# A change to a kernel

A Trainium2 kernel in Tile for eight cores. Each change is traced through the code before it is run; then its result is given, and at the end why.

## The inputs

From the reference program:

~~~python
kernel_name = 'mk_cond_seq_d2_seqx_r4_c5be8f'
~~~

The reference program's inputs, by name, type and shape, before any split over the cores:

~~~text
x: bfloat16 [64, 64, 256]
cond_256: bfloat16 [64, 64]
L0_cond_norm_w: bfloat16 [256, 64]
L0_cond_up_w: bfloat16 [2048, 256]
L0_cond_down_w: bfloat16 [256, 1024]
L1_cond_Wd: bfloat16 [128, 256]
L1_cond_bd: bfloat16 [128]
L1_cond_Wu: bfloat16 [256, 128]
L1_cond_bu: bfloat16 [256]
L1_cond_Wdd: bfloat16 [32768, 64]
L1_cond_bdd: bfloat16 [32768]
L1_cond_Wdu: bfloat16 [32768, 64]
L1_cond_bdu: bfloat16 [32768]
~~~

## The kernel

This version passes the check below.

~~~python
import concourse.bass as bass
import concourse.tile as tile
from concourse import mybir
from concourse.libnrt import PhysicalAddress, get_dma_mask_from_physical, logical_to_physical_core_id
from concourse.masks import make_identity
AF = mybir.ActivationFunctionType
ALU = mybir.AluOpType
AX = mybir.AxisListType
BF = mybir.dt.bfloat16
F16 = mybir.dt.float16
F32 = mybir.dt.float32
ALL = ("core_a", "core_b", "hbm")
GROUPS = [list(range(8))]
def input_shard_spec():
    return {
        "x": (ALL, None, None),
        "L0_cond_down_w": (None, ALL),
        "L1_cond_Wd": (ALL, None),
        "L1_cond_Wu": (ALL, None),
        "L1_cond_Wdd": (ALL, None),
        "L1_cond_bdd": (ALL,),
        "L1_cond_Wdu": (ALL, None),
        "L1_cond_bdu": (ALL,),
    }
def kernel(tc: tile.TileContext, ins: dict, outs: list) -> None:
    nc = tc.nc
    x = ins["x"]
    cond = ins["cond_256"]
    norm_w = ins["L0_cond_norm_w"]
    up_w = ins["L0_cond_up_w"]
    down_w = ins["L0_cond_down_w"]
    Wd, bd = ins["L1_cond_Wd"], ins["L1_cond_bd"]
    Wu, bu = ins["L1_cond_Wu"], ins["L1_cond_bu"]
    Wdd, bdd = ins["L1_cond_Wdd"], ins["L1_cond_bdd"]
    Wdu, bdu = ins["L1_cond_Wdu"], ins["L1_cond_bdu"]
    out = outs[0]
    E = mybir.EngineType
    with (
        tc.sbuf_pool(name="const", bufs=1) as cp,
        tc.sbuf_pool(name="work", bufs=2) as wp,
        tc.psum_pool(name="ps", bufs=2) as pp,
        tc.manual_schedule(engines={E.PE, E.Activation, E.DVE, E.Pool, E.SP}),
    ):
        asum = cp.tile([128, 1], F32, name="asum")
        asums = cp.tile([128, 8, 1], F32, name="asums")
        dnS = cp.tile([128, 256], BF, name="dnS")
        wdT = cp.tile([128, 8, 256], BF, name="wdT")
        gsrc = [cp.tile([128, 8, 256], BF, name=f"gsrc{w}") for w in range(2)]
        grecv = [cp.tile([128, 8, 256], BF, name=f"grecv{w}") for w in range(2)]
        fin = [cp.tile([128, 256], BF, name=f"fin{t}") for t in range(4)]
        every = [cp.tile([128, 8, 256], BF, name=f"every{t}") for t in range(4)]
        up_sb = [[cp.tile([128, 4, 256], BF, name=f"up_sb{hf}{g}") for g in range(2)] for hf in range(2)]
        upT = [[cp.tile([128, 2, 512], BF, name=f"upT{hf}{g}") for g in range(2)] for hf in range(2)]
        dn_sb = cp.tile([128, 2, 128], BF, name="dn_sb")
        cond2 = cp.tile([64, 2, 64], BF, name="cond2")
        wdd = cp.tile([128, 32, 64], BF, name="wdd")
        x_sb = cp.tile([128, 4, 256], BF, name="x_sb")
        nw = cp.tile([128, 2, 64], BF, name="nw")
        wdu = cp.tile([128, 32, 64], BF, name="wdu")
        wd_n = cp.tile([16, 256], BF, name="wd_n")
        bdd_n = cp.tile([16, 256], BF, name="bdd_n")
        wu_n = cp.tile([32, 128], BF, name="wu_n")
        bdu_n = cp.tile([32, 128], BF, name="bdu_n")
        bd_sb = cp.tile([128, 1], BF, name="bd_sb")
        bu_sb = cp.tile([128, 256], BF, name="bu_sb")
        idb = cp.tile([128, 128], BF, name="idb")
        idf = cp.tile([128, 128], F32, name="idf")
        idh = cp.tile([128, 128], F16, name="idh")
        cTs = cp.tile([128, 64], BF, name="cTs")
        cTu = cp.tile([128, 64], BF, name="cTu")
        ones = cp.tile([128, 128], F32, name="ones")
        mhalf = cp.tile([128, 4], F32, name="mhalf")
        warm = cp.tile([128, 8], F32, name="warm")
        wz = cp.tile([128, 512], BF, name="wz")
        nc.vector.memset(warm[:], 0.0)
        nc.vector.memset(wz[:], 0.0)
        nc.vector.memset(ones[:], 1.0)
        def up_load(hf, g):
            r0 = (1024 if g == 0 else 0) + hf * 512
            nc.sync.dma_start(out=up_sb[hf][g][:], in_=up_w[r0:r0 + 512, :].rearrange("(j p) d -> p j d", p=128))
        up_load(0, 0)
        nc.scalar.dma_start(out=cond2[:], in_=cond[:, :].rearrange("b (o h) -> b o h", o=1).broadcast_to([64, 2, 64]))
        nc.sync.dma_start(out=x_sb[:], in_=x[:, :, :].rearrange("b s d -> (b s) d").rearrange("(t p) d -> p t d", p=128))
        nc.scalar.dma_start(out=nw[:], in_=norm_w[:, :].rearrange("(t p) h -> p t h", p=128))
        nc.scalar.activation(out=warm[:], in_=warm[:], func=AF.Gelu)
        up_load(0, 1)
        nc.sync.dma_start(out=dn_sb[:], in_=down_w[:, :].rearrange("(t p) f -> p t f", p=128))
        up_load(1, 0)
        up_load(1, 1)
        pid = nc.vector.partition_id()
        wps = pp.tile([128, 512], F32, name="wps", tag="gp")
        for i in range(5):
            nc.tensor.matmul(wps[:], lhsT=wz[:, 0:128], rhs=wz[:], start=True, stop=True)
        with tc.collective(
            replica_groups=GROUPS, sems=8,
            shared_outs=[asums[:], wdT[:], grecv[0][:], grecv[1][:]] + [e[:] for e in every],
        ) as cc:
            def gather(i, dst, src):
                cc.remote_dma_broadcast_einops(dst[:], src[:], remote_sem=cc.sems[i], repeat="R p f -> S p R f")
                cc.wait_inc(cc.sems[i], 16, acquire=[dst[:]])
            make_identity(nc, idb[:])
            nc.gpsimd.dma_start(out=bdd_n[:], in_=bdd[:].rearrange("(n d) -> n d", d=256))
            nc.gpsimd.dma_start(out=wd_n[:], in_=Wd[:, :])
            nc.gpsimd.dma_start(out=bdu_n[:], in_=bdu[:].rearrange("(d n) -> d n", n=128))
            nc.gpsimd.dma_start(out=wu_n[:], in_=Wu[:, :])
            nc.gpsimd.dma_start(out=bd_sb[:], in_=bd[:].rearrange("(p o) -> p o", o=1))
            nc.gpsimd.dma_start(out=bu_sb[:], in_=bu[:].rearrange("(o d) -> o d", o=1).broadcast_to([128, 256]))
            nc.gpsimd.memset(mhalf[:], -0.5)
            nc.vector.tensor_copy(out=idh[:], in_=idb[:])
            nc.vector.tensor_copy(out=idf[:], in_=idb[:])
            ups = {}
            def up_t(hf, g):
                ups[hf, g] = tp = pp.tile([128, 2, 4, 128], BF, name="tpu", tag="tr")
                for k in range(2):
                    for j in range(4):
                        nc.tensor.transpose(tp[:, k, j, :], up_sb[hf][g][:, j, k * 128:(k + 1) * 128], idb[:])
            def up_c(hf, g, copy):
                copy(out=upT[hf][g][:], in_=ups[hf, g][:].rearrange("p k j f -> p k (j f)"))
            hT = cp.tile([128, 2, 512], BF, name="hT")
            sc = cp.tile([128, 2, 8], F32, name="sc")
            xps = {}
            def x_t(tt):
                xps[tt] = xp = pp.tile([128, 2, 4, 64], BF, name="xp", tag="vp")
                for dt in range(2):
                    for u in range(2):
                        nc.tensor.transpose(xp[:, dt, 2 * u:2 * u + 2, :].rearrange("p b s -> p (b s)"), x_sb[:, tt * 2 + u, dt * 128:(dt + 1) * 128], idb[:])
            def x_c(tt):
                for dt in range(2):
                    nc.vector.tensor_tensor(
                        out=hT[:, dt, tt * 256:(tt + 1) * 256].rearrange("p (b s) -> p b s", b=4),
                        in0=xps[tt][:, dt, :, :],
                        in1=sc[:, dt, tt * 4:(tt + 1) * 4].rearrange("p (b o) -> p b o", o=1).broadcast_to([128, 4, 64]),
                        op=ALU.mult)
            wT = [cp.tile([128, 2048], BF, name=f"wT{w}") for w in range(2)]
            bases = [cp.tile([128, 32], F32, name=f"base{w}") for w in range(2)]
            base_n = cp.tile([16, 256], F32, name="base_n")
            base_un = cp.tile([32, 128], F32, name="base_un")
            bps, gts, mps, mts = {}, {}, {}, {}
            def base_pool(w):
                dst, bias, wgt = ((base_n, bdd_n, wd_n), (base_un, bdu_n, wu_n))[w]
                nc.gpsimd.tensor_scalar(out=dst[:], in0=bias[:], scalar1=0.1, scalar2=0.0, op0=ALU.mult, op1=ALU.add)
                nc.gpsimd.tensor_tensor(out=dst[:], in0=dst[:], in1=wgt[:], op=ALU.add)
            def base_t(w):
                if w == 0:
                    base_nv = base_n[:].rearrange("n (p t) -> n t p", t=2)
                    bps[0] = pp.tile([128, 2, 16], F32, name="bpd", tag="mm")
                    for t in range(2):
                        nc.tensor.transpose(bps[0][:, t, :], base_nv[:, t, :], idf[:16, :16])
                else:
                    bps[1] = pp.tile([128, 32], F32, name="bpu", tag="mm")
                    nc.tensor.transpose(bps[1][:], base_un[:], idf[:32, :32])
            def base_c(w):
                if w == 0:
                    nc.vector.tensor_copy(out=bases[0][:].rearrange("p (n t) -> p n t", t=2), in_=bps[0][:].rearrange("p t n -> p n t"))
                else:
                    nc.vector.tensor_copy(out=bases[1][:], in_=bps[1][:])
            def gen_t(w, g):
                src = wdd if w == 0 else wdu
                gts[w, g] = tp = pp.tile([128, 8, 128], BF, name="tp", tag="tr")
                for i in range(8):
                    e = g * 8 + i
                    nc.tensor.transpose(tp[:, i, :], src[:, 2 * e:2 * e + 2, :].rearrange("p s h -> p (s h)"), idb[:])
            def gen_tc(w, g, copy):
                tp = gts[w, g]
                if w == 0:
                    copy(out=wT[0][:].rearrange("q (p j) -> q j p", j=16)[:, g * 8:(g + 1) * 8, :], in_=tp[:])
                else:
                    copy(out=wT[1][:, g * 1024:(g + 1) * 1024], in_=tp[:].rearrange("q i p -> q (i p)"))
            def gen_m(w, m):
                mps[w, m] = mp = [pp.tile([128, 8, 64], F32, name="mp", tag="mm") for s in range(2)]
                for i in range(8):
                    e = m * 8 + i
                    for s in range(2):
                        nc.tensor.matmul(mp[s][:, i, :], lhsT=wT[w][s * 64:(s + 1) * 64, e * 128:(e + 1) * 128], rhs=cTs[s * 64:(s + 1) * 64, :], start=True, stop=True)
            def gen_o(w, m, s):
                ks = slice(m * 16 + s, (m + 1) * 16, 2)
                if w == 0:
                    o4 = gsrc[0][:].rearrange("p s (k b) -> p k s b", b=8)[:, ks]
                else:
                    o4 = gsrc[1][:].rearrange("p s (b k) -> p k s b", k=32)[:, ks]
                return o4, bases[w][:, ks].rearrange("p (k s b) -> p k s b", s=1, b=1).broadcast_to([128, 8, 8, 8])
            def gen_a(w, m, s):
                mts[w, m, s] = gt = wp.tile([128, 512], BF, name="gt", tag="gt", bufs=4)
                nc.scalar.copy(out=gt[:], in_=mps[w, m][s][:].rearrange("p k c -> p (k c)"))
            def gen_p(w, m, s):
                o4, bs = gen_o(w, m, s)
                nc.gpsimd.tensor_tensor(out=o4, in0=mts[w, m, s][:].rearrange("p (k s b) -> p k s b", s=8, b=8), in1=bs, op=ALU.add)
            def gen_v(w, m, s):
                o4, bs = gen_o(w, m, s)
                nc.vector.tensor_tensor(out=o4, in0=mps[w, m][s][:].rearrange("p k (s b) -> p k s b", b=8), in1=bs, op=ALU.add)
            def gen_x(w):
                cc.remote_dma_broadcast_einops(grecv[w][:], gsrc[w][:], remote_sem=cc.sems[2 + w], rearrange="R p S f -> S p R f")
                cc.wait_inc(cc.sems[2 + w], 16, acquire=[grecv[w][:]])
            hs, qqs, dqs, x1s, x1bs, qTs, x1Ts, gps, vps, gls, m_, s_, tps, dps, xtps, nps, dTs, upps = ({} for _ in range(18))
            e0 = cp.tile([128, 4], F32, name="e0")
            rm = cp.tile([128, 4], F32, name="rm")
            mw = cp.tile([128, 1], F32, name="mw")
            ss = cp.tile([128, 4], F32, name="ss")
            ms = cp.tile([128, 4], F32, name="ms")
            r = cp.tile([128, 4], F32, name="r")
            def UG(t, hf):
                gps[t, hf] = gp = pp.tile([128, 512], F32, name="gp", tag="gp")
                for k in range(2):
                    nc.tensor.matmul(gp[:], lhsT=hT[:, k, t * 128:(t + 1) * 128], rhs=upT[hf][0][:, k, :], start=(k == 0), stop=(k == 1))
            def UV(t, hf):
                vps[t, hf] = vp = pp.tile([128, 512], F32, name="vp", tag="vp")
                for k in range(2):
                    nc.tensor.matmul(vp[:], lhsT=hT[:, k, t * 128:(t + 1) * 128], rhs=upT[hf][1][:, k, :], start=(k == 0), stop=(k == 1))
            def G(t, hf):
                gls[t, hf] = gl = wp.tile([128, 512], BF, name="gl", tag="gl", bufs=3)
                nc.scalar.activation(out=gl[:], in_=gps[t, hf][:], func=AF.Gelu, scale=r[:, t:t + 1])
            def H(t, hf):
                if hf == 0:
                    hs[t] = wp.tile([128, 1026], BF, name="h", tag="h", bufs=4)
                nc.vector.tensor_tensor(out=hs[t][:, hf * 512:(hf + 1) * 512], in0=vps[t, hf][:], in1=gls[t, hf][:], op=ALU.mult)
            def R(t, hf):
                if hf == 0:
                    nc.vector.tensor_reduce(out=hs[t][:, 1024:1025], in_=hs[t][:, 0:512], axis=AX.X, op=ALU.max, apply_absolute_value=True)
                    return
                am = wp.tile([128, 1], F32, name="am", tag="am")
                nc.vector.tensor_reduce(out=am[:], in_=hs[t][:, 512:1025], axis=AX.X, op=ALU.max, apply_absolute_value=True)
                m_[t] = wp.tile([128, 1], F32, name="m", tag="m", bufs=4)
                nc.vector.tensor_scalar(out=m_[t][:], in0=am[:], scalar1=e0[:, t:t + 1], scalar2=1.0 / 127.0, op0=ALU.max, op1=ALU.mult)
                s_[t] = wp.tile([128, 1], F32, name="s_", tag="s_", bufs=4)
                nc.vector.reciprocal(out=s_[t][:], in_=m_[t][:])
            def QQ(t, eng, u0=0, u1=2):
                if u0 == 0:
                    qqs[t] = wp.tile([128, 1024], F16, name="qq", tag="qq", bufs=3)
                sl = slice(u0 * 512, u1 * 512)
                eng.tensor_scalar(out=qqs[t][:, sl], in0=hs[t][:, sl], scalar1=s_[t][:], scalar2=1536.0, op0=ALU.mult, op1=ALU.add)
            def DQ(t):
                dqs[t] = wp.tile([128, 1], F32, name="dq", tag="dq", bufs=4)
                nc.gpsimd.tensor_tensor(out=dqs[t][:], in0=m_[t][:], in1=rm[:, t:t + 1], op=ALU.mult)
            def Q(t, j0=0, j1=8):
                tps[t, j0] = tp = pp.tile([128, j1 - j0, 128], F16, name="tpq", tag="tr")
                for j in range(j0, j1):
                    nc.tensor.transpose(tp[:, j - j0, :], qqs[t][:, j * 128:(j + 1) * 128], idh[:])
            def QC(t, eng, j0=0, j1=8):
                if j0 == 0:
                    qTs[t] = wp.tile([128, 8, 128], BF, name="qT", tag="qT")
                if eng == "a":
                    nc.scalar.activation(out=qTs[t][:, j0:j1, :], in_=tps[t, j0][:], func=AF.Copy, bias=-1536.0)
                else:
                    nc.vector.tensor_scalar(out=qTs[t][:, j0:j1, :], in0=tps[t, j0][:], scalar1=-1536.0, scalar2=None, op0=ALU.add)
            def D(t, j0=0, j1=8):
                if j0 == 0:
                    dps[t] = pp.tile([128, 256], F32, name="dp", tag="mm")
                for j in range(j0, j1):
                    nc.tensor.matmul(dps[t][:], lhsT=qTs[t][:, j, :], rhs=wdT[:, j, :], start=(j == 0), stop=(j == 7))
            def DX(t):
                x1s[t] = wp.tile([128, 256], BF, name="x1", tag="x1", bufs=4)
                nc.vector.scalar_tensor_tensor(out=x1s[t][:], in0=dps[t][:], scalar=dqs[t][:], in1=x_sb[:, t, :], op0=ALU.mult, op1=ALU.add)
            def XB(t):
                x1bs[t] = wp.tile([128, 256], F32, name="x1b", tag="x1b", bufs=4)
                nc.gpsimd.tensor_tensor(out=x1bs[t][:], in0=x1s[t][:], in1=bu_sb[:], op=ALU.add)
            def X(t):
                xtps[t] = xtp = pp.tile([128, 2, 128], BF, name="xtp", tag="tr")
                x1v = x1s[t][:].rearrange("q (p t) -> q t p", t=2)
                for dt in range(2):
                    nc.tensor.transpose(xtp[:, dt, :], x1v[:, dt, :], idb[:])
            def XC(t, copy):
                x1Ts[t] = wp.tile([128, 2, 128], BF, name="x1T", tag="x1T")
                copy(out=x1Ts[t][:], in_=xtps[t][:])
            def N(t):
                nps[t] = np_ = pp.tile([128, 128], F32, name="np_", tag="mm")
                for b in range(2):
                    bb = t * 2 + b
                    for dt in range(2):
                        nc.tensor.matmul(
                            np_[:, b * 64:(b + 1) * 64],
                            lhsT=grecv[0][:].rearrange("p r (n t b) -> p (r n) t b", b=8, t=2)[:, :, dt, bb],
                            rhs=x1Ts[t][:, dt, b * 64:(b + 1) * 64], start=(dt == 0), stop=(dt == 1))
            def NC(t):
                dTs[t] = wp.tile([128, 128], BF, name="dT", tag="dT", bufs=4)
                nc.scalar.activation(out=dTs[t][:], in_=nps[t][:], func=AF.Relu, bias=bd_sb[:])
            def P(t):
                upps[t] = upp = pp.tile([128, 256], F32, name="upp", tag="mm")
                for b in range(2):
                    bb = t * 2 + b
                    nc.tensor.matmul(upp[b * 64:(b + 1) * 64, :].rearrange("p (r k) -> p r k", r=8), lhsT=dTs[t][:, b * 64:(b + 1) * 64], rhs=grecv[1][:].rearrange("p r (b k) -> p r b k", b=8)[:, :, bb, :], start=True, stop=True)
            def F(t):
                nc.vector.tensor_tensor(out=fin[t][:], in0=upps[t][:], in1=x1bs[t][:], op=ALU.add)
            def S(t):
                ofl = out[:, :, :].rearrange("b s d -> (b s) d").rearrange("(r t p) d -> t p r d", r=8, t=4)
                for arm in tc.SwitchCoreId([E.Pool, E.SP], n=128):
                    rank = arm.logical % 8
                    root = arm.logical - rank
                    phys = [logical_to_physical_core_id(root + q, arm.node_id_4) for q in range(8)]
                    to = PhysicalAddress.from_phys(phys[0], node_id=arm.node_id_4)
                    masks = [get_dma_mask_from_physical(p, phys[0]) for p in phys]
                    cc.remote_dma(every[t][:, rank, :], fin[t][:], remote_sem=cc.sems[4 + t], pid=to.pnc, routing_id=to.rid, dma_engine_mask=masks[rank])
                    if rank == 0:
                        cc.wait_inc(cc.sems[4 + t], sum(m.bit_count() for m in masks), acquire=[every[t][:]])
                        nc.sync.dma_start(out=ofl[t], in_=every[t][:])
            acopy, vcopy = nc.scalar.copy, nc.vector.tensor_copy
            def square(t, eng):
                junk = wp.tile([128, 256], BF, name="junk", tag="junk", bufs=4)
                if eng == "a":
                    nc.scalar.activation(out=junk[:], in_=x_sb[:, t, :], func=AF.Square, accum_out=ss[:, t:t + 1])
                else:
                    nc.vector.tensor_tensor_reduce(out=junk[:], in0=x_sb[:, t, :], in1=x_sb[:, t, :], scale=1.0, scalar=0.0, op0=ALU.mult, op1=ALU.add, accum_out=ss[:, t:t + 1])
            up_t(0, 0)
            up_c(0, 0, vcopy)
            square(0, "a")
            square(1, "a")
            square(3, "a")
            ctp = pp.tile([128, 64], BF, name="ctp", tag="mm")
            nc.tensor.transpose(ctp[:], cond2[:].rearrange("b j h -> b (j h)"), idb[:64, :64])
            nwp = pp.tile([128, 128], BF, name="nwp", tag="mm")
            nc.tensor.transpose(nwp[:], nw[:].rearrange("p t h -> p (t h)"), idb[:])
            nc.vector.tensor_copy(out=cTu[:], in_=ctp[:])
            nwT = cp.tile([128, 128], BF, name="nwT")
            nc.vector.tensor_copy(out=nwT[:], in_=nwp[:])
            square(2, "v")
            x_t(0)
            scps = [pp.tile([128, 64], F32, name="scp", tag="mm") for dt in range(2)]
            for dt in range(2):
                nc.tensor.matmul(scps[dt][:], lhsT=nwT[dt * 64:(dt + 1) * 64, :], rhs=cTu[dt * 64:(dt + 1) * 64, :], start=True, stop=True)
            for dt in range(2):
                nc.vector.tensor_scalar(out=sc[:, dt, :], in0=scps[dt][:, bass.ds(pid * 8, 8)], scalar1=1.0, scalar2=None, op0=ALU.add)
            nc.vector.tensor_scalar(out=ms[:], in0=ss[:], scalar1=1.0 / 256, scalar2=1e-6, op0=ALU.mult, op1=ALU.add)
            x_c(0)
            junk2 = cp.tile([128, 256], BF, name="junk2")
            nc.scalar.activation(out=junk2[:], in_=dn_sb[:].rearrange("p t f -> p (t f)"), func=AF.Abs, accum_out=asum[:])
            gather(0, asums, asum)
            nc.gpsimd.tensor_tensor(out=r[:], in0=ms[:], in1=mhalf[:], op=ALU.pow)
            nc.scalar.dma_start(out=wdd[:], in_=Wdd[:, :].rearrange("(p j) h -> p j h", j=32))
            nc.scalar.dma_start(out=wdu[:, 0:16, :], in_=Wdu[0:2048, :].rearrange("(d p) h -> p d h", p=128))
            up_t(0, 1)
            up_c(0, 1, vcopy)
            x_t(1)
            tpd = pp.tile([128, 256], BF, name="tpd", tag="mm")
            for dt in range(2):
                nc.tensor.transpose(tpd[:, dt * 128:(dt + 1) * 128], dn_sb[:, dt, :], idb[:])
            dnT = cp.tile([128, 256], BF, name="dnT")
            nc.vector.tensor_copy(out=dnT[:], in_=tpd[:])
            nc.vector.tensor_scalar(out=cTs[:], in0=cTu[:], scalar1=0.1, scalar2=None, op0=ALU.mult)
            UG(0, 0)
            G(0, 0)
            smp = pp.tile([128, 8], F32, name="smp", tag="mm")
            nc.tensor.matmul(smp[:], lhsT=ones[:], rhs=asums[:].rearrange("p r o -> p (r o)"), start=True, stop=True)
            sms = cp.tile([128, 1], F32, name="sms")
            nc.vector.tensor_reduce(out=sms[:], in_=smp[:], axis=AX.X, op=ALU.add)
            ir = cp.tile([128, 4], F32, name="ir")
            nc.vector.reciprocal(out=ir[:], in_=r[:])
            nc.vector.tensor_scalar(out=mw[:], in0=sms[:], scalar1=1.0 / (256 * 1024), scalar2=1e-5, op0=ALU.mult, op1=ALU.max)
            nc.vector.tensor_scalar(out=e0[:], in0=ir[:], scalar1=1e-5, scalar2=None, op0=ALU.mult)
            sw = cp.tile([128, 1], F32, name="sw")
            nc.vector.reciprocal(out=sw[:], in_=mw[:])
            nc.vector.tensor_scalar(out=rm[:], in0=r[:], scalar1=mw[:], scalar2=None, op0=ALU.mult)
            tq = cp.tile([128, 256], BF, name="tq")
            nc.vector.tensor_scalar(out=tq[:], in0=dnT[:], scalar1=sw[:], scalar2=192.0, op0=ALU.mult, op1=ALU.add)
            tq2 = cp.tile([128, 256], BF, name="tq2")
            nc.vector.tensor_scalar(out=tq2[:], in0=tq[:], scalar1=193.0, scalar2=191.0, op0=ALU.min, op1=ALU.max)
            nc.vector.tensor_scalar(out=dnS[:], in0=tq2[:], scalar1=-192.0, scalar2=None, op0=ALU.add)
            nc.vector.memset(wdu[:, 16, 0:2], 0.0)
            base_pool(0)
            gather(1, wdT, dnS)
            nc.sync.dma_start(out=wdu[:, 16:32, :], in_=Wdu[2048:4096, :].rearrange("(d p) h -> p d h", p=128))
            base_pool(1)
            up_t(1, 0)
            up_c(1, 0, acopy)
            UV(0, 0)
            H(0, 0)
            up_t(1, 1)
            up_c(1, 1, vcopy)
            x_c(1)
            UG(0, 1)
            G(0, 1)
            UV(0, 1)
            H(0, 1)
            base_t(0)
            base_c(0)
            gen_t(0, 0)
            gen_tc(0, 0, acopy)
            R(0, 0)
            gen_t(0, 1)
            gen_tc(0, 1, acopy)
            R(0, 1)
            QQ(0, nc.gpsimd)
            DQ(0)
            UG(1, 0)
            UV(1, 0)
            G(1, 0)
            H(1, 0)
            R(1, 0)
            gen_m(0, 0)
            gen_a(0, 0, 0)
            gen_a(0, 0, 1)
            gen_p(0, 0, 0)
            gen_p(0, 0, 1)
            UG(1, 1)
            UV(1, 1)
            G(1, 1)
            H(1, 1)
            gen_m(0, 1)
            gen_a(0, 1, 0)
            gen_a(0, 1, 1)
            gen_p(0, 1, 0)
            gen_p(0, 1, 1)
            gen_x(0)
            R(1, 1)
            Q(0)
            QC(0, "a")
            QQ(1, nc.gpsimd)
            DQ(1)
            UG(2, 0)
            UV(2, 0)
            G(2, 0)
            H(2, 0)
            R(2, 0)
            base_t(1)
            base_c(1)
            gen_t(1, 0)
            gen_tc(1, 0, acopy)
            UG(2, 1)
            UV(2, 1)
            G(2, 1)
            H(2, 1)
            gen_t(1, 1)
            gen_tc(1, 1, acopy)
            R(2, 1)
            D(0)
            DX(0)
            XB(0)
            UG(3, 0)
            UV(3, 0)
            G(3, 0)
            H(3, 0)
            R(3, 0)
            gen_m(1, 0)
            gen_a(1, 0, 0)
            gen_a(1, 0, 1)
            gen_p(1, 0, 0)
            gen_p(1, 0, 1)
            Q(1)
            QC(1, "a")
            UG(3, 1)
            UV(3, 1)
            G(3, 1)
            gen_m(1, 1)
            gen_a(1, 1, 0)
            gen_a(1, 1, 1)
            gen_p(1, 1, 0)
            gen_p(1, 1, 1)
            gen_x(1)
            QQ(2, nc.gpsimd)
            DQ(2)
            H(3, 1)
            R(3, 1)
            QQ(3, nc.vector, 0, 1)
            QQ(3, nc.vector, 1, 2)
            DQ(3)
            X(0)
            XC(0, acopy)
            D(1)
            DX(1)
            XB(1)
            N(0)
            NC(0)
            Q(2)
            QC(2, "a")
            X(1)
            XC(1, acopy)
            P(0)
            F(0)
            S(0)
            Q(3, 0, 4)
            QC(3, "a", 0, 4)
            D(2)
            DX(2)
            XB(2)
            Q(3, 4, 8)
            QC(3, "v", 4, 8)
            N(1)
            NC(1)
            D(3, 0, 4)
            X(2)
            XC(2, acopy)
            D(3, 4, 8)
            DX(3)
            P(1)
            F(1)
            S(1)
            N(2)
            NC(2)
            XB(3)
            X(3)
            XC(3, vcopy)
            P(2)
            F(2)
            S(2)
            N(3)
            NC(3)
            P(3)
            F(3)
            S(3)
~~~

## The check

Each version is built for the chip and then run in the instruction-level simulator with its race detector on. The run must end, and the outputs must be finite and agree with the reference within bounds. A version can fail by a data race, a semaphore race, a deadlock, NaN or inf, wrong values, a read of memory that it has not written, or a refusal by the build. The simulator fills memory that was never written with NaN and refuses most reads of bytes that still belong to an earlier tile. Tile gives a tile its slot at its first write; tiles of one tag take their slots in the order in which the code first writes them, while other ready work may be reordered; a deadlock over slots is found when the kernel is built. The race detector takes semaphore waits and drains, with what follows from them, as order. Queue order serves between TensorE's matmuls and transposes, except in the row-tile case below; on another engine it does not order a compute instruction's write after an earlier compute instruction's read, whatever the distance. It also counts as data races, when nothing orders them, two engines on one PSUM bank and 32-partition quadrant, reads included; two matmuls from different row tiles of one tiling mode into one bank and quadrant; and two Pool instructions in which different Q7 cores both read or both write the same 16 partitions, the cores being counted from each operand's start partition. A wait on an engine's compute instruction covers its earlier compute instructions. Most reads of SBUF or PSUM bytes last written under another tensor's name are refused, padding included.

## Change 1, to the kernel above

~~~diff
--- before.py
+++ after.py
@@ -174,10 +174,7 @@
                         nc.tensor.matmul(mp[s][:, i, :], lhsT=wT[w][s * 64:(s + 1) * 64, e * 128:(e + 1) * 128], rhs=cTs[s * 64:(s + 1) * 64, :], start=True, stop=True)
             def gen_o(w, m, s):
                 ks = slice(m * 16 + s, (m + 1) * 16, 2)
-                if w == 0:
-                    o4 = gsrc[0][:].rearrange("p s (k b) -> p k s b", b=8)[:, ks]
-                else:
-                    o4 = gsrc[1][:].rearrange("p s (b k) -> p k s b", k=32)[:, ks]
+                o4 = gsrc[w][:].rearrange("p s (k b) -> p k s b", b=8)[:, ks]
                 return o4, bases[w][:, ks].rearrange("p (k s b) -> p k s b", s=1, b=1).broadcast_to([128, 8, 8, 8])
             def gen_a(w, m, s):
                 mts[w, m, s] = gt = wp.tile([128, 512], BF, name="gt", tag="gt", bufs=4)
@@ -277,7 +274,7 @@
                 upps[t] = upp = pp.tile([128, 256], F32, name="upp", tag="mm")
                 for b in range(2):
                     bb = t * 2 + b
-                    nc.tensor.matmul(upp[b * 64:(b + 1) * 64, :].rearrange("p (r k) -> p r k", r=8), lhsT=dTs[t][:, b * 64:(b + 1) * 64], rhs=grecv[1][:].rearrange("p r (b k) -> p r b k", b=8)[:, :, bb, :], start=True, stop=True)
+                    nc.tensor.matmul(upp[b * 64:(b + 1) * 64, :].rearrange("p (r k) -> p r k", r=8), lhsT=dTs[t][:, b * 64:(b + 1) * 64], rhs=grecv[1][:].rearrange("p r (k b) -> p r k b", b=8)[:, :, :, bb], start=True, stop=True)
             def F(t):
                 nc.vector.tensor_tensor(out=fin[t][:], in0=upps[t][:], in1=x1bs[t][:], op=ALU.add)
             def S(t):
@@ -361,10 +358,9 @@
             up_t(1, 0)
             up_c(1, 0, acopy)
             UV(0, 0)
-            H(0, 0)
             up_t(1, 1)
             up_c(1, 1, vcopy)
-            x_c(1)
+            H(0, 0)
             UG(0, 1)
             G(0, 1)
             UV(0, 1)
@@ -375,30 +371,33 @@
             gen_tc(0, 0, acopy)
             R(0, 0)
             gen_t(0, 1)
-            gen_tc(0, 1, acopy)
             R(0, 1)
             QQ(0, nc.gpsimd)
             DQ(0)
             UG(1, 0)
             UV(1, 0)
             G(1, 0)
+            gen_tc(0, 1, acopy)
             H(1, 0)
-            R(1, 0)
+            x_c(1)
             gen_m(0, 0)
-            gen_a(0, 0, 0)
+            gen_v(0, 0, 0)
             gen_a(0, 0, 1)
-            gen_p(0, 0, 0)
             gen_p(0, 0, 1)
             UG(1, 1)
             UV(1, 1)
             G(1, 1)
-            H(1, 1)
             gen_m(0, 1)
-            gen_a(0, 1, 0)
+            gen_v(0, 1, 0)
             gen_a(0, 1, 1)
-            gen_p(0, 1, 0)
             gen_p(0, 1, 1)
             gen_x(0)
+            H(1, 1)
+            R(1, 0)
+            base_t(1)
+            base_c(1)
+            gen_t(1, 0)
+            gen_tc(1, 0, acopy)
             R(1, 1)
             Q(0)
             QC(0, "a")
@@ -408,70 +407,64 @@
             UV(2, 0)
             G(2, 0)
             H(2, 0)
-            R(2, 0)
-            base_t(1)
-            base_c(1)
-            gen_t(1, 0)
-            gen_tc(1, 0, acopy)
+            gen_t(1, 1)
+            gen_tc(1, 1, acopy)
+            D(0)
+            gen_m(1, 0)
+            gen_v(1, 0, 0)
+            gen_a(1, 0, 1)
+            gen_p(1, 0, 1)
+            DX(0)
             UG(2, 1)
             UV(2, 1)
             G(2, 1)
+            gen_m(1, 1)
+            gen_v(1, 1, 0)
+            gen_a(1, 1, 1)
+            gen_p(1, 1, 1)
+            gen_x(1)
             H(2, 1)
-            gen_t(1, 1)
-            gen_tc(1, 1, acopy)
-            R(2, 1)
-            D(0)
-            DX(0)
             XB(0)
+            R(2, 0)
             UG(3, 0)
             UV(3, 0)
             G(3, 0)
-            H(3, 0)
-            R(3, 0)
-            gen_m(1, 0)
-            gen_a(1, 0, 0)
-            gen_a(1, 0, 1)
-            gen_p(1, 0, 0)
-            gen_p(1, 0, 1)
+            R(2, 1)
+            QQ(2, nc.gpsimd)
+            DQ(2)
             Q(1)
             QC(1, "a")
+            H(3, 0)
             UG(3, 1)
             UV(3, 1)
             G(3, 1)
-            gen_m(1, 1)
-            gen_a(1, 1, 0)
-            gen_a(1, 1, 1)
-            gen_p(1, 1, 0)
-            gen_p(1, 1, 1)
-            gen_x(1)
-            QQ(2, nc.gpsimd)
-            DQ(2)
+            X(0)
+            XC(0, acopy)
             H(3, 1)
+            R(3, 0)
+            N(0)
+            NC(0)
             R(3, 1)
+            D(1)
             QQ(3, nc.vector, 0, 1)
             QQ(3, nc.vector, 1, 2)
             DQ(3)
-            X(0)
-            XC(0, acopy)
-            D(1)
             DX(1)
             XB(1)
-            N(0)
-            NC(0)
             Q(2)
             QC(2, "a")
+            Q(3, 0, 4)
             X(1)
-            XC(1, acopy)
             P(0)
             F(0)
             S(0)
-            Q(3, 0, 4)
             QC(3, "a", 0, 4)
+            XC(1, acopy)
+            Q(3, 4, 8)
+            QC(3, "v", 4, 8)
             D(2)
             DX(2)
             XB(2)
-            Q(3, 4, 8)
-            QC(3, "v", 4, 8)
             N(1)
             NC(1)
             D(3, 0, 4)
@@ -482,9 +475,9 @@
             P(1)
             F(1)
             S(1)
+            XB(3)
             N(2)
             NC(2)
-            XB(3)
             X(3)
             XC(3, vcopy)
             P(2)
~~~

### Trace

1. Hunks, in order.
- `gen_o`: `gsrc[1]` now uses the `(k b)` view with b=8 for both w.
- `P`: the `grecv[1]` view becomes `(k b)`, indexed `[:, :, :, bb]`.
- Early order: `H(0, 0)` goes behind `up_c(1, 1, vcopy)`; `x_c(1)` leaves its place (tag `vp`, buffer `hT`).
- Middle order: `gen_tc(0, 1, acopy)` later (tag `tr`); `x_c(1)` behind `H(1, 0)`; `gen_v` replaces `gen_a`/`gen_p` for s=0 (tag `mm`, buffer `gsrc`); `H(1, 1)` and `R(1, 0)` later; `base_t(1)` and `gen_t(1, 0)` earlier.
- Later order: `D(0)`, `gen_m(1, 0)`, `gen_v(1, 0, 0)`, `gen_a(1, 0, 1)`, `gen_p(1, 0, 1)`, `DX(0)`; then `gen_m(1, 1)` and `gen_x(1)` earlier; `R(2, *)`, `X(0)`, `N(0)`, `D(1)`, `Q(3, *)`, `XC(1)` moved (tags `mm`, `tr`).
- Tail: `XB(3)` moves ahead of `N(2)` (Pool only).

2. Layout. Does the new `gsrc[1]` order agree with its reader? The writer places local k (0..31), b (0..7) at f = k*8+b. For w=1, m=0, s=0, `ks` is 0,2,..,14; for m=1, s=1 it is 17,19,..,31. The view `p k s b` matches the operand's `p (k s b)`. `gen_x(1)` permutes ranks and S only. `P` reads `"p r (k b) -> p r k b", b=8` at bb, so shape [128, 8, 32], contracted on 128 partitions and written to `p (r k)`. Column r*32+k is the same as before. The rhs step is now 8 elements, a legal free-dimension step. Values agree.

3. `gen_v` operands. `in0=mps[w, m][s]` is PSUM and `in1` is SBUF `bases`; the output is SBUF bf16. The Trainium skill allows VectorE one PSUM tensor input, so this is legal. The DVE reads mp[0] while ACT reads mp[1]; each tile has a bank of its own. DVE writes even k and Pool writes odd k of `gsrc`, so bytes are disjoint, and all writes are traced before `gen_x`. No conflict shows here.

4. `x_c(1)` and tag `vp` (bufs=2). Does `UV(0, 1)` have a slot? First writes in order: `x_t(0)` A, `x_t(1)` B, `UV(0, 0)` A after `x_c(0)`, then `UV(0, 1)`. B now stays held until `x_c(1)`, behind `H(1, 0)`. A is released by `H(0, 0)`, which is traced before `UV(0, 1)`. If slots come from a free pool, `UV(0, 1)` takes A, `H(0, 1)` frees it, `UV(1, 0)` takes A, `H(1, 0)` frees it, and then `x_c(1)` frees B. If slots rotated strictly, `UV(0, 1)` would wait on B while `x_c(1)` waits behind `H(0, 1)`, a cycle. Tile allocates from a free pool, so this place is taken as survivable. `hT` columns 256:512 are first read by `UG(2, 0)`, traced after `x_c(1)`; `UG(1, *)` reads 128:256, written by `x_c(0)`. The data order holds.

5. Tag `tr` (bufs=2), early part. `gen_t(0, 0)` is freed by its ACT copy; `gen_t(0, 1)` by `gen_tc(0, 1)`, now behind `G(1, 0)` on ACT. `G(1, 0)` needs `UG(1, 0)`, which needs only a `gp` slot, and no `tr` tile is first written in between. `gen_t(1, 0)`, `Q(0)`, `gen_t(1, 1)`, `Q(1)`, `X(0)` each have an earlier copy-out two tiles back. Closed.

6. Tag `mm` (bufs=2: `tc.psum_pool(name="ps", bufs=2)`; no override on any `mm` tile). First pass: `bpd` is freed by `base_c(0)`. `gen_m(0, 0)` takes both slots, since `[pp.tile(... tag="mm") for s in range(2)]` makes two tiles. `gen_v(0, 0, 0)` and `gen_a(0, 0, 1)` free them. `gen_m(0, 1)` takes both, freed the same way by the DVE and ACT. `bpu` takes one, freed by `base_c(1)`. Nothing is stuck so far.

7. Tag `mm`, middle trip. `D(0)` writes `dps[0]` into slot A. Its only reader is `DX(0)`: `in0=dps[t][:]`. The code then runs `gen_m(1, 0)`, needing two slots with A held. Matmul i=0, s=0 first-writes mp[0] into slot B. Matmul i=0, s=1 first-writes mp[1] and needs a slot. B is live because `gen_v(1, 0, 0)` has yet to read it; A is released only after `DX(0)`.

8. Can `DX(0)` run at that point? It is a `nc.vector.scalar_tensor_tensor`, and on the DVE it stands after `gen_v(1, 0, 0)`: the listing is `gen_m(1, 0)`, `gen_v(1, 0, 0)`, `gen_a(1, 0, 1)`, `gen_p(1, 0, 1)`, `DX(0)`. `gen_v(1, 0, 0)` reads all of `mps[1, 0][0]`, i.e. `mp[0][:, i, :]` for i=0..7. The loop `for i in range(8): ... for s in range(2)` interleaves, so i=1..7 for s=0 stand on the PE queue behind i=0, s=1. The Trainium skill says matmuls start and complete in program order.

9. The chain closes: mp[1]'s first write waits for `DX(0)`; `DX(0)` waits in DVE order for `gen_v(1, 0, 0)`; that waits for mp[0] i=1; that waits on the PE behind mp[1]'s first write. Could the DVE take `DX(0)` first, its inputs being ready? The kernel is under `tc.manual_schedule(engines={E.PE, E.Activation, E.DVE, E.Pool, E.SP})`, which names both engines, so code order should bind there. Before the change `DX(0)` stood directly after `D(0)` and no `mm` tile was held when `gen_m(1, 0)` began.

10. Does either slot choice avoid it? Three `mm` tiles (dp0, mp[0], mp[1]) must be live together with two slots, so neither a free pool nor a rotation helps.

11. Remaining places. `N(0)`/`NC(0)`, `D(1)`/`DX(1)`, `P(0)`/`F(0)`, `D(2)`/`DX(2)` take `mm` one at a time with earlier readers. In the tail of `tr`, `Q(2)` is freed by `QC(2, "a")`, `Q(3, 0, 4)` and `X(1)` take the two, and `QC(3, "a", 0, 4)` frees one before `Q(3, 4, 8)`. `R(2, 0)` behind `H(2, 1)` touches only columns 0:512 and 1024 of `hs[2]`. `XB(3)` follows `DX(3)`. These close.

12. Weighing: the layout and `gen_v` edits hold. The move of `DX(0)` behind `gen_v(1, 0, 0)` needs three tiles in two `mm` slots, and is met on every schedule that keeps PE and DVE code order. The `vp` question of step 4 is a weaker second path to the same kind of failure. The forecast is a slot deadlock found when the kernel is built.

Verdict before the run: it deadlocks (chance of passing: 6 in 100).

### Result

The version deadlocked.

~~~text
concourse.bass_interp.DeadlockException: Deadlock detected!
Tile mp_497 (needed by I-499, InstMatmult from kernel.py::174) is waiting for a slot of tag 'mm' of pool 'ps' (bufs=2); all of that tag's slots are held by dp_487, mp_496.
If the tiles on a line above must be live at the same time, raise bufs= for their tag or give some of them another tag.
Core 0, ins I-500, InstMatmult from kernel.py::174 deadlocked waiting for instruction I-499, InstMatmult from kernel.py::174 to start in instruction I-500
Core 0, ins I-501, InstMatmult from kernel.py::174 deadlocked waiting for instruction I-500, InstMatmult from kernel.py::174 to start in instruction I-501
Core 0, ins I-504, InstMatmult from kernel.py::174 deadlocked waiting for instruction I-500, InstMatmult from kernels/tile_own_7
~~~

## Trying a fix

Steps 7 to 9 found this fault. `dp_487` is `dps[0]`, `mp_496` is `mp[0]`, and `I-499` is the first write of `mp_497`, `mp[1]`; `I-500` and `I-501` queue behind it. The last line is cut. `DX(0)` must precede `gen_v(1, 0, 0)` on VectorE.

~~~diff
--- before.py
+++ after.py
@@ -411,9 +411,9 @@
             gen_tc(1, 1, acopy)
             D(0)
+            DX(0)
             gen_m(1, 0)
             gen_v(1, 0, 0)
             gen_a(1, 0, 1)
             gen_p(1, 0, 1)
-            DX(0)
             UG(2, 1)
             UV(2, 1)
~~~

`DX(0)` needs only `D(0)`, `DQ(0)` and `x_sb`, so it releases `dps[0]` before `gen_v(1, 0, 0)` enters the VectorE queue, and both `mm` slots can serve `mp`. No buffer is added. Later uses of `mm`, `tr`, `vp`, `qT` and `x1T` recount without a cycle. The remaining risk is a hidden fault in the reordered tail or in the interleaved VectorE and Pool writes of `gsrc`; it looks small. Chance of passing: 90 in 100.

The patched version passed the check.

The run confirms that releasing `dps[0]` early breaks the cycle, and that no second fault hid behind it; the patched version was not run on a chip. The patch cures the fault and gives up only the place of `DX(0)` behind `gen_v(1, 0, 0)`. The cause's "must precede" holds while `D(0)` stays ahead of `gen_m(1, 0)`, with `gen_m`'s interleaved loop, the shared tag `mm` and the code order of both engines as they are; moving `D(0)` behind it too was another way, not run. No further place needs mending.

## Why change 1 failed

The deciding rule is the message's own: when every slot of a tag is held, the next tile of that tag waits for a release. A release that depends, through queue order, on that same tile's first write never comes.

Before the change, `DX(0)` followed `D(0)` directly, so its release of the slot waited for nothing that `gen_m(1, 0)` had still to write.

On a chip. The build stops while the instructions are being ordered, so no program exists and nothing reaches a chip.

The trace in hindsight. Steps 7 to 9 decided it, and they hold.

Step 4's doubt over `vp`, called a "weaker second path" in step 12, is settled by the runs. The patched version passed with `x_t(1)` and `x_c(1)` where the change has them, so a free pool of slots serves that order. It differs from the failing version only in the place of `DX(0)`, which shows that this move alone caused the failure and that the remaining places of step 11 close.

To carry over. When the last reader of a tile, in PSUM or SBUF, is moved behind later work on its engine, count the tiles of that tag that must be live together before that reader runs, and compare with `bufs`, including a helper that allocates two at once.
